# Layer norm, gated decay linear attention, and a routed LoRA layer

A Trainium2 kernel in Tile, and a series of changes to it. Each change is traced through the code, then its result is given.

The kernel normalises 1024 tokens, routes and computes a LoRA expert layer, and projects q, k, v and gate through two nested levels of seven-product matrix multiplication: 112 rounds of seven products, at most one product per slot k of the main loop. Each finished (head, batch) pair becomes one of 64 `attend` generators, whose eight steps are advanced by the `later` table and by `stages`, while Pool's `encode` prepares operands two rounds ahead. From the first q/k round to the end of the drain, `manual_schedule` keeps PE, Activation, DVE, Pool and SP in written order; everywhere else ready work may be reordered. After the loop a drain finishes the last items while the output projection begins from `gated` tiles and scaled `wo` weights. The gated results travel through the DRAM tiles `g_kept`, stored by `attend` and read back by `load_gated`.

## The inputs

The reference program's inputs, by name, type and shape:

~~~text
L0_attn_hidden_states: float32 [2, 512, 512]
L0_attn_qkv_w: float32 [12288, 512]
L0_attn_out_w: float32 [512, 4096]
L0_attn_gate_w: float32 [4096, 512]
L0_attn_norm_w: float32 [4096]
L0_ffn_W_base: float32 [512, 512]
L0_ffn_b_base: float32 [512]
L0_ffn_W_router: float32 [8, 512]
L0_ffn_A: float32 [8, 16, 512]
L0_ffn_B: float32 [8, 512, 16]
~~~

## The kernel

This version passes the check below.

~~~python
from collections import defaultdict
from contextlib import ExitStack
import numpy as np
import concourse.bass as bass
import concourse.tile as tile
from concourse import mybir
from concourse._compat import with_exitstack
from concourse.masks import make_identity
F32 = mybir.dt.float32
AF = mybir.ActivationFunctionType
ALU = mybir.AluOpType
AX = mybir.AxisListType
PSUM = bass.MemoryType.PSUM
DRAM = bass.MemoryType.DRAM
P = 128
B, S, HID = 2, 512, 512
H, D = 32, 128
KC = HID // P
TB = S // P
NT = B * TB
HG = 4
NG = H // HG
NP = H // 2
NE, R = 8, 16
ER = NE * R
SCALING = 32 / R
EPS = 1e-5
LOWEST = -3.0e38
SLOPE = (1 / 2 ** (8 / H)) ** (np.arange(H) + 1.0) * (1.0 - 1 / (32 - 1 + 1e-5) + 1e-5)
BLOCK_DECAY = [float(x) for x in np.exp(-SLOPE * P).astype(np.float32)]
@with_exitstack
def attn_moe_kernel(ctx: ExitStack, tc: tile.TileContext, x, qk_w, v_w, gate_w, out_w, norm_w,
                    decay, base_w, base_b, router_a_w, lora_b, out):
    nc = tc.nc
    dram = ctx.enter_context(tc.tile_pool(name="dram", bufs=1, space=DRAM))
    keep = ctx.enter_context(tc.tile_pool(name="keep", bufs=1))
    ps = ctx.enter_context(tc.tile_pool(name="ps", bufs=1, space=PSUM))
    attention = ctx.enter_context(ExitStack())
    work = attention.enter_context(tc.tile_pool(name="work", bufs=1))
    projections = ctx.enter_context(ExitStack())
    def right(name):
        return projections.enter_context(tc.tile_pool(name=name, bufs=1, side="right"))
    seeded = [ps.tile([P, 512], F32, tag=f"sd{i}", name=f"sd{i}") for i in range(3)]
    banks = {"fr": 2, "sc": 2, "at": 1}
    def bank(tag):
        return ps.tile([P, 512], F32, tag=tag, name=f"ps_{tag}", bufs=banks[tag])
    RING = {"qk": (2, 5), "v": (1, 5), "gate": (1, 3), "scores": (1, 3), "gT": (1, 2), "sq": (1, 1)}
    def ring(tag, shape=None):
        n, bufs = RING[tag]
        return work.tile(shape or [P, n * 512], F32, tag=tag, name=tag, bufs=bufs)
    def mm(o, lhsT, rhs, start, stop):
        nc.tensor.matmul(o, lhsT, rhs, start=start, stop=stop)
    ssq = [keep.tile([P, S], F32, tag=f"ssq{b}", name=f"ssq{b}") for b in range(B)]
    ident = keep.tile([P, P], F32, tag="ident", name="ident")
    ones = keep.tile([P, 1], F32, tag="ones", name="ones")
    nw = keep.tile([P, H], F32, tag="nw", name="nw")
    g_kept = [dram.tile([P, 2, 2, B, S // 2], F32, tag=f"g_kept{p}", name=f"g_kept{p}") for p in range(NP)]
    v_kept, gate_kept = ([dram.tile([P, 2, HG, B, S], F32, tag=f"{n}_kept{i}", name=f"{n}_kept{i}")
                          for i in range(NG // 2)] for n in ("v", "gate"))
    x_kept, x_base = (dram.tile([P, NT, HID], F32, tag=n, name=n) for n in ("x_kept", "x_base"))
    routed = dram.tile([P, NT, NE + ER], F32, tag="routed", name="routed")
    def inv_sqrt(sp, mean_sq, n, name, scale=None):
        a = sp.tile([P, n], F32, tag=f"{name}a", name=f"{name}a")
        y = sp.tile([P, n], F32, tag=f"{name}y", name=f"{name}y")
        z = sp.tile([P, n], F32, tag=f"{name}z", name=f"{name}z")
        if scale is None:
            nc.vector.tensor_scalar_add(a, mean_sq, EPS)
        else:
            nc.vector.tensor_scalar(a, mean_sq, scale, EPS, ALU.mult, ALU.add)
        nc.scalar.activation(z, a, AF.Sqrt)
        nc.vector.reciprocal(y, z)
        nc.vector.tensor_tensor(z, y, y, ALU.mult)
        nc.vector.tensor_tensor(z, z, a, ALU.mult)
        nc.vector.tensor_scalar(z, z, -0.5, 1.5, ALU.mult, ALU.add)
        nc.vector.tensor_tensor(y, y, z, ALU.mult)
        return y
    xs = right("xs")
    aw = right("aw")
    VG = 2 * (NG // 2)
    NSET = VG + NG
    blocks, sums2, operand = {}, {}, {}
    def kind(n):
        return 2 if n >= VG else n % 2
    def load_block(n, fo, ko):
        t = blocks[n, fo, ko] = aw.tile([P, 2, 2, 256], F32, tag="raw", name="raw", bufs=5)
        ks = slice(2 * ko, 2 * ko + 2)
        for i in range(2):
            if kind(n) == 0:
                nc.sync.dma_start(t[:, i], v_w[n - n % 2 + i][:, ks, fo * 256 : (fo + 1) * 256])
            elif kind(n) == 1:
                h = 4 * (n - n % 2) + 4 * i + 2 * fo
                nc.sync.dma_start(t[:, i], gate_w[h : h + 2, :, ks, :].rearrange("f p k d -> p f (k d)"))
            else:
                nc.sync.dma_start(t[:, :, i, :],
                                  qk_w[4 * (n - VG) + 2 * fo + i][:, :, ks, :].rearrange("p u k d -> p u (k d)"))
    def inner(n, block, fi, ki):
        x_, y_ = (ki, fi) if kind(n) == 0 else (fi, ki)
        return block[:, :, x_, y_ * P : (y_ + 1) * P]
    def encode(n, q):
        def outer(k, a, b, op):
            t = sums2[n, k] = aw.tile([P, 2, 2, 256], F32, tag="s", name="s", bufs=3)
            nc.gpsimd.tensor_tensor(t, a, b, op)
        b = {(i, j): blocks.get((n, i, j)) for i in range(2) for j in range(2)}
        if q == 6:
            outer(1, b[1, 0], b[1, 1], ALU.add)
            yield
            outer(2, sums2[n, 1], b[0, 0], ALU.subtract)
            yield
        elif q == 7:
            outer(3, b[0, 0], b[1, 0], ALU.subtract)
        elif q == 3:
            t = sums2[n, 4] = sums2[n, 2]
            nc.gpsimd.tensor_tensor(t, b[0, 1], t, ALU.subtract)
        for _ in range(1 if q == 6 else 3):
            yield
        block = {1: b[0, 0], 2: b[0, 1], 3: sums2.get((n, 4)), 4: b[1, 1], 5: sums2.get((n, 1)),
                 6: sums2.get((n, 2)), 7: sums2.get((n, 3))}[q]
        a11, a12, a21, a22 = (inner(n, block, i, j) for i in range(2) for j in range(2))
        e = aw.tile([P, 4, 2, P], F32, tag="e", name="e", bufs=3)
        nc.gpsimd.tensor_tensor(e[:, 0], a21, a22, ALU.add)
        yield
        nc.gpsimd.tensor_tensor(e[:, 1], e[:, 0], a11, ALU.subtract)
        yield
        nc.gpsimd.tensor_tensor(e[:, 2], a11, a21, ALU.subtract)
        yield
        nc.gpsimd.tensor_tensor(e[:, 3], a12, e[:, 1], ALU.subtract)
        operand[n, q] = {1: a11, 2: a12, 3: e[:, 3], 4: a22, 5: e[:, 0], 6: e[:, 1], 7: e[:, 2]}
    rounds = []
    for n in range(NSET):
        start = {0: [(0, 1), (1, 1), (0, 6)], 1: [(0, 4), (1, 6)]}.get(n, [(n, 1), (n - 1, 4), (n, 6)])
        rounds += start + [(n, q) for q in (2, 5, 7, 3)]
    rounds.append((NSET - 1, 4))
    xnT = xs.tile([P, KC, S], F32, tag="xnT", name="xnT")
    b22 = xs.tile([P, 2, S], F32, tag="b22", name="b22")
    xsum = [xs.tile([P, 2, S], F32, tag=f"xsum{i}", name=f"xsum{i}") for i in range(4)]
    xt = [xs.tile([P, 4, S // 2], F32, tag=f"xt{q}", name=f"xt{q}") for q in range(1, 8)]
    b11, b21 = xnT[:, 0:2], xnT[:, 2:4]
    b12 = ring("qk", [P, 2, S])
    with tc.tile_pool(name="setup", bufs=1, side="right") as sp:
        x_sb = [sp.tile([P, HID], F32, tag=f"x{t}", name=f"x{t}") for t in range(NT)]
        make_identity(nc, ident)
        nc.gpsimd.memset(ones, 1.0)
        wra = sp.tile([P, KC, NE + ER], F32, tag="wra", name="wra")
        wbase = sp.tile([P, KC, HID], F32, tag="wbase", name="wbase")
        for t in range(NT):
            nc.sync.dma_start(x_sb[t], x[t * P : (t + 1) * P, :])
            if t == 2:
                nc.sync.dma_start(wra, router_a_w)
        load_block(0, 0, 0)
        nc.sync.dma_start(wbase, base_w)
        for fo, ko in ((1, 0), (1, 1), (0, 1)):
            load_block(0, fo, ko)
        load_block(1, 0, 0)
        nc.sync.dma_start(nw, norm_w)
        for i in range(2):
            for _ in encode(*rounds[i]):
                pass
        nc.gpsimd.tensor_scalar(nw, nw, 0.5, None, ALU.mult)
        def tokens(t, c):
            b, tt = divmod(t, TB)
            of = slice(tt * P, (tt + 1) * P)
            return xnT[:, c, of] if b == 0 else b12[:, c, of] if c < 2 else b22[:, c - 2, of]
        ra_sb = sp.tile([P, NT, NE + ER], F32, tag="ra_sb", name="ra_sb")
        stats = sp.tile([P, NT, 6], F32, tag="stats", name="stats")
        mv = sp.tile([P, NT, 2], F32, tag="mv", name="mv")
        for g, ts in enumerate(((0,), (1, 2), (3, 4, 5), (6, 7))):
            for t in ts:
                nc.vector.bn_stats(stats[:, t, :], x_sb[t])
                nc.vector.bn_aggr(mv[:, t, :], stats[:, t, :])
            rstd = inv_sqrt(sp, mv[:, ts[0] : ts[-1] + 1, 1], len(ts), f"ln{g}")
            for i, t in enumerate(ts):
                b, tt = divmod(t, TB)
                of = slice(tt * P, (tt + 1) * P)
                xn = ring("gate")
                nc.vector.tensor_scalar(xn, x_sb[t], mv[:, t, 0:1], rstd[:, i : i + 1],
                                        ALU.subtract, ALU.mult)
                tp = bank("fr")
                for c in range(KC):
                    nc.tensor.transpose(tp[:, c * P : (c + 1) * P], xn[:, c * P : (c + 1) * P], ident)
                tp = tp.rearrange("p (c s) -> p c s", c=KC)
                if b == 0:
                    nc.scalar.copy(xnT[:, :, of], tp)
                else:
                    nc.scalar.copy(b12[:, :, of], tp[:, 0:2])
                    nc.scalar.copy(b22[:, :, of], tp[:, 2:4])
                ra = bank("sc")
                for c in range(KC):
                    mm(ra[:, : NE + ER], tokens(t, c), wra[:, c, :], c == 0, c == KC - 1)
                nc.scalar.copy(ra_sb[:, t, :], ra[:, : NE + ER])
        nc.sync.dma_start(routed, ra_sb)
        nc.vector.tensor_tensor(xsum[0], b12, b11, ALU.subtract)
        nc.vector.tensor_tensor(xsum[1], b22, xsum[0], ALU.subtract)
        nc.vector.tensor_tensor(xsum[2], b22, b12, ALU.subtract)
        nc.vector.tensor_tensor(xsum[3], b21, xsum[1], ALU.subtract)
        xo = dict(zip(range(1, 8), (b11, b21, b22, xsum[3], xsum[0], xsum[1], xsum[2])))
        HB = S // 2
        for q in (1, 6, 2, 5, 7, 3, 4):
            i11, i12, i21, i22 = (xo[q][:, c, j * HB : (j + 1) * HB] for c in range(2) for j in range(2))
            t = xt[q - 1]
            nc.vector.tensor_tensor(t[:, 0], i12, i11, ALU.subtract)
            nc.vector.tensor_tensor(t[:, 1], i22, t[:, 0], ALU.subtract)
            nc.vector.tensor_tensor(t[:, 2], i22, i12, ALU.subtract)
            nc.vector.tensor_tensor(t[:, 3], i21, t[:, 1], ALU.subtract)
        for t in range(NT):
            bp = seeded[t % 3]
            for c in range(KC):
                mm(bp, tokens(t, c), wbase[:, c, :], c == 0, c == KC - 1)
            o = ring("scores")
            nc.scalar.copy(o, bp)
            nc.sync.dma_start(x_base[:, t, :], o)
    aw2 = right("aw2")
    state_of = {}
    outer_sums = {}
    def temp(tag):
        return aw2.tile([P, 512], F32, tag=tag, name=tag, bufs=1 if tag.endswith("2") else 2)
    def inner_product(o, r, i, first):
        n, q = rounds[r]
        a = operand[n, q][i]
        x_ = {1: xo[q][:, 0, :HB], 2: xo[q][:, 1, :HB], 3: xo[q][:, 1, HB:], 4: xt[q - 1][:, 3],
              5: xt[q - 1][:, 0], 6: xt[q - 1][:, 1], 7: xt[q - 1][:, 2]}[i]
        for u in range(2):
            if kind(n) == 0:
                nc.tensor.matmul(o.rearrange("p (g j d) -> p j g d", g=2, j=2)[:, u], x_[:, u * P : (u + 1) * P],
                                 a, start=first and u == 0, stop=True, skip_group_check=True)
            else:
                nc.tensor.matmul(o[:, u * HB : (u + 1) * HB], a[:, u], x_, start=first and u == 0, stop=True,
                                 skip_group_check=True)
    ADDED = {1: [(None, "x1")], 6: [("x1", "u2")], 5: [("u2", "u4")], 7: [("u2", "u3"), ("u4", (1, 1))],
             2: [("x1", (0, 0))], 3: [("u4", (0, 1))], 4: [("u3", (1, 0))]}
    qk = {}
    def place(n, fo, to, ij):
        fi, ti = divmod(ij, 2)
        if kind(n) < 2:
            return ring("v")
        item = 4 * (n - VG) + 2 * fo + fi, to
        if item not in qk:
            qk[item] = ring("qk", [P, 2, S])
        return qk[item][:, :, ti * HB : (ti + 1) * HB]
    def result(n, fo, to, ij, v):
        fi, ti = divmod(ij, 2)
        if kind(n) == 1:
            nc.scalar.activation(v, v, AF.Tanh, scale=0.5)
        else:
            nc.scalar.activation(v, v, AF.Silu)
        if kind(n) < 2:
            kept = (v_kept, gate_kept)[kind(n)][n // 2]
            nc.sync.dma_start(kept[:, :, 2 * fo + fi, to, ti * HB : (ti + 1) * HB],
                              v.rearrange("p (u y) -> p u y", u=2))
        elif ij in (1, 2):
            complete((4 * (n - VG) + 2 * fo + fi, to))
    def after(r, i):
        n, q = rounds[r]
        st = state_of[r]
        adds = ADDED[q]
        def put(ij, v, more):
            for (_, to), t in zip(adds, more):
                new = isinstance(to, str)
                o = outer_sums[n, to][ij] if new else place(n, *to, ij)
                def halves(t):
                    return t.rearrange("p (u y) -> p u y", u=2) if len(o.shape) == 3 else t
                if t is None:
                    nc.scalar.copy(o, v)
                else:
                    nc.vector.tensor_tensor(o, halves(v), halves(t), ALU.add)
                if not new:
                    result(n, *to, ij, o)
        def addends(ij):
            return [outer_sums[n, src][ij] if src else None for src, _ in adds]
        def taken(tag, v, ij):
            got = []
            for j, t in enumerate(addends(ij)):
                o = temp(tag + "2" * j)
                if t is None:
                    nc.scalar.copy(o, v)
                else:
                    nc.vector.tensor_tensor(o, v, t, ALU.add)
                got.append(o)
            return got
        if i == 1:
            st["pb"] = seeded[0]
            nc.scalar.copy(st["pb"], st["pa"])
        elif i == 5:
            if len(adds) == 1:
                st["y"] = taken("y", st["pc"], 3)
            else:
                st["y"] = temp("y")
                nc.scalar.copy(st["y"], st["pc"])
        elif i == 2:
            put(0, st["pa"], addends(0))
        elif i == 6:
            st["pd"] = seeded[1 + r % 2]
            nc.scalar.copy(st["pd"], st["pb"])
            st["w"] = taken("w", st["pb"], 1)
        elif i == 3:
            put(1, st["pc"], st["w"])
        elif i == 7:
            if len(adds) == 1:
                put(3, st["pd"], st["y"])
            else:
                c = temp("w2")
                nc.vector.tensor_tensor(c, st["pd"], st["y"], ALU.add)
                put(3, c, addends(3))
        elif i == 4:
            put(2, st["pd"], addends(2))
    moe = {}
    def route():
        f = work.tile([P, 4, NT, NE], F32, tag="squares", name="squares", bufs=2)
        g = work.tile([P, 8, NT], F32, tag="kd", name="kd", bufs=2)
        lg, prio, hit1, hit2 = (f[:, i] for i in range(4))
        c1, m2, c2, w1, w2 = (g[:, i] for i in range(5))
        hl = moe["hl"] = ring("qk", [P, NT, NE, R])
        nc.sync.dma_start(lg, routed[:, :, :NE])
        nc.sync.dma_start(hl, routed[:, :, NE:].rearrange("p t (e r) -> p t e r", e=NE))
        for e in range(NE):
            nc.gpsimd.memset(prio[:, :, e : e + 1], float(NE - e))
        def wide(v):
            return v.unsqueeze(2).to_broadcast([P, NT, NE])
        def largest(m, c, hit):
            nc.vector.tensor_reduce(m, lg, AX.X, ALU.max)
            nc.vector.tensor_tensor(hit, lg, wide(m), ALU.is_equal)
            nc.vector.tensor_tensor(hit, hit, prio, ALU.mult)
            nc.vector.tensor_reduce(c, hit, AX.X, ALU.max)
            nc.vector.tensor_tensor(hit, hit, wide(c), ALU.is_equal)
        m1 = temp("w")[:, :NT]
        largest(m1, c1, hit1)
        nc.vector.scalar_tensor_tensor(lg, hit1, LOWEST, lg, ALU.mult, ALU.add)
        largest(m2, c2, hit2)
        nc.vector.tensor_tensor(w2, m1, m2, ALU.subtract)
        nc.scalar.activation(w2, w2, AF.Tanh, scale=0.5)
        nc.vector.tensor_scalar(w1, w2, SCALING / 2, SCALING / 2, ALU.mult, ALU.add)
        nc.vector.tensor_scalar(w2, w2, -SCALING / 2, SCALING / 2, ALU.mult, ALU.add)
        nc.vector.tensor_tensor(hit1, hit1, wide(w1), ALU.mult)
        nc.vector.tensor_tensor(hit2, hit2, wide(w2), ALU.mult)
        nc.vector.tensor_tensor(hit1, hit1, hit2, ALU.add)
        hl = hl.rearrange("p t e r -> p (t e) r")
        nc.vector.tensor_tensor(hl, hl, hit1.rearrange("p t e -> p (t e)").unsqueeze(2).to_broadcast([P, NT * NE, R]),
                                ALU.mult)
    def transpose_experts():
        hT = moe["hT"] = ring("qk", [P, NT, P])
        moe["wlb"], moe["bias"] = ring("scores"), ring("scores")
        nc.sync.dma_start(moe["wlb"], lora_b)
        nc.sync.dma_start(moe["bias"], base_b.partition_broadcast(P))
        for q in range(2):
            tp = bank("at")
            for i in range(4):
                nc.tensor.transpose(tp[:, i * P : (i + 1) * P],
                                    moe["hl"][:, q * 4 + i].rearrange("p e r -> p (e r)"), ident)
            nc.scalar.copy(hT[:, 4 * q : 4 * q + 4, :], tp.rearrange("p (t n) -> p t n", t=4))
    def experts(t):
        o, x_ = ring("gate"), ring("gate")
        nc.sync.dma_start(o, x_base[:, t, :])
        nc.sync.dma_start(x_, x[t * P : (t + 1) * P, :])
        nc.gpsimd.tensor_tensor(o, o, moe["bias"], ALU.add)
        nc.gpsimd.tensor_tensor(o, o, x_, ALU.add)
        lp = bank("at")
        mm(lp, moe["hT"][:, t, :], moe["wlb"], True, True)
        nc.vector.tensor_tensor(o, o, lp, ALU.add)
        nc.sync.dma_start(x_kept[:, t, :], o)
    later = defaultdict(list)
    ready = {}
    items = []
    now = [0]
    seen = set()
    def complete(item):
        items.append(item)
        g = running[len(items) - 1] = attend(*item)
        ready[len(items) - 1] = now[0] + 4
        for slots in (2, 3, 6):
            later[now[0] + slots].append(g)
    def attend(head, b):
        s_, u, f = head // 8, head // HG % 2, head % HG
        q, k = qk[head, b][:, 0], qk.pop((head, b))[:, 1]
        squares = work.tile([P, 4, TB - 1, 32], F32, tag="squares", name="squares", bufs=2)
        nc.vector.transpose(squares.rearrange("p c j d -> p j c d"), k[:, : (TB - 1) * P])
        yield
        kept = dram.tile([P, 4, TB - 1, 32], F32, tag="k_kept", name="k_kept", bufs=3)
        nc.sync.dma_start(kept, squares)
        mask = work.tile([P, 2, P], F32, tag="mask", name="mask", bufs=3)
        nc.sync.dma_start(mask[:, 0, :], decay[head][:, :P])
        nc.sync.dma_start(mask[:, 1, :], decay[head][P - 1, P : 2 * P].partition_broadcast(P))
        yield
        kt = work.tile([P, 4, TB - 1, 32], F32, tag="kt", name="kt", bufs=2)
        for c in range(4):
            nc.sync.dma_start(kt[32 * c : 32 * c + 32], kept[:, c].rearrange("(a i) j d -> i a j d", a=4))
        v = ring("v")
        nc.sync.dma_start(v, v_kept[s_][:, u, f, b, :])
        yield
        pc = bank("sc")
        for j in range(TB):
            mm(pc[:, j * P : (j + 1) * P], k[:, j * P : (j + 1) * P], q[:, j * P : (j + 1) * P], True, True)
        sc = ring("scores", [P, TB, P])
        nc.vector.tensor_tensor(sc, pc.rearrange("p (j n) -> p j n", j=TB),
                                mask[:, 0, :].unsqueeze(1).to_broadcast([P, TB, P]), ALU.mult)
        qd = work.tile([P, TB - 1, P], F32, tag="qd", name="qd", bufs=3)
        nc.gpsimd.tensor_tensor(qd, q[:, P:].rearrange("p (j n) -> p j n", j=TB - 1),
                                mask[:, 1, :].unsqueeze(1).to_broadcast([P, TB - 1, P]), ALU.mult)
        gate = ring("gate")
        nc.sync.dma_start(gate, gate_kept[s_][:, u, f, b, :])
        yield
        kd = work.tile([P, TB - 1, P], F32, tag="kd", name="kd", bufs=2)
        nc.scalar.activation(kd.rearrange("p j (a d) -> p a j d", a=4), kt, AF.Copy,
                             scale=mask[:, 0, P - 1 : P])
        yield
        pu = bank("sc")
        for j in range(TB - 1):
            mm(pu[:, j * P : (j + 1) * P], kd[:, j, :], v[:, j * P : (j + 1) * P], True, True)
        state = work.tile([P, TB - 1, D], F32, tag="state", name="state", bufs=2)
        nc.vector.tensor_copy(state[:, 0, :], pu[:, :P])
        for j in range(1, TB - 1):
            nc.vector.scalar_tensor_tensor(state[:, j, :], state[:, j - 1, :], BLOCK_DECAY[head],
                                           pu[:, j * P : (j + 1) * P], ALU.mult, ALU.add)
        yield
        pa = bank("at")
        for j in range(TB):
            o = pa[:, j * P : (j + 1) * P]
            mm(o, v[:, j * P : (j + 1) * P], sc[:, j, :], True, j == 0)
            if j:
                mm(o, state[:, j - 1, :], qd[:, j - 1, :], False, True)
        if b not in seen:
            seen.add(b)
            nc.scalar.activation(ssq[b], pa, AF.Square)
        else:
            sq = ring("sq")
            nc.scalar.activation(sq, pa, AF.Square)
            nc.gpsimd.tensor_tensor(ssq[b], ssq[b], sq, ALU.add)
        gT = ring("gT")
        nc.vector.scalar_tensor_tensor(gT, gate, 1.0, pa, ALU.add, ALU.mult)
        yield
        nc.sync.dma_start(g_kept[head // 2][:, :, head % 2, b, :], gT.rearrange("p (f s) -> p f s", f=2))
        yield
    running = {}
    ITEMS = H * B
    def stages():
        for i in range(ITEMS + 2):
            if i < ITEMS:
                while i not in ready or ready[i] > now[0]:
                    yield None
                next(running[i])
            if 1 <= i <= ITEMS:
                next(running[i - 1])
            if i < ITEMS:
                yield True
            if 1 <= i <= ITEMS:
                next(running[i - 1])
                yield True
            if i >= 2:
                next(running[i - 2])
                later[now[0] + 2].append(running[i - 2])
                yield True
    stage = stages()
    SLOTS = ((0, 1), (0, 5), (0, 2), (1, 7), (0, 6), (0, 3), (1, 4))
    credit = 0.0
    in_order = ctx.enter_context(ExitStack())
    for k in range(7 * len(rounds) + 7):
        now[0] = k
        r0, m = divmod(k, 7)
        if m == 0:
            if r0 < len(rounds) and rounds[r0] == (VG, 1):
                in_order.enter_context(tc.manual_schedule(engines={getattr(mybir.EngineType, e) for e in (
                    "PE", "Activation", "DVE", "Pool", "SP")}))
            if r0 == 2:
                route()
            if r0 == 5:
                transpose_experts()
            if r0 in range(8, 8 + 3 * NT, 3):
                experts((r0 - 8) // 3)
            if r0 + 2 < len(rounds):
                coming = encode(*rounds[r0 + 2])
            if r0 < len(rounds):
                n, q = rounds[r0]
                state_of[r0] = {}
                for _, to in ADDED[q]:
                    if to == "u3":
                        outer_sums[n, to] = outer_sums[n, "u2"]
                    elif isinstance(to, str):
                        if (n, q) == (1, 1):
                            t = [ring("qk", [P, 2, 512]) for _ in range(2)]
                            outer_sums[n, to] = [t[ij // 2][:, ij % 2] for ij in range(4)]
                        else:
                            t = aw2.tile([P, 4, 512], F32, tag="sum", name="sum", bufs=3)
                            outer_sums[n, to] = [t[:, ij] for ij in range(4)]
                if n + 1 < NSET:
                    for fo, ko in {5: ((0, 0),), 7: ((1, 0), (1, 1)), 3: ((0, 1),)}.get(q, ()):
                        if (n + 1, fo, ko) not in blocks:
                            load_block(n + 1, fo, ko)
        for g in later.pop(k, ()):
            next(g)
        back, i = SLOTS[m]
        r = r0 - back
        if 0 <= r < len(rounds):
            st = state_of[r]
            if i in (1, 5):
                st["pa" if i == 1 else "pc"] = bank("fr" if kind(rounds[r][0]) == 2 or i == 1 else "sc")
            inner_product(st[{1: "pa", 2: "pa", 5: "pc", 3: "pc", 6: "pb", 7: "pd", 4: "pd"}[i]], r, i, i in (1, 5))
            after(r, i)
        if r0 + 2 < len(rounds):
            next(coming, None)
        if items:
            credit = min(credit + 24 / 49, 1.5)
            if credit >= 1 and next(stage):
                credit -= 1
    projections.close()
    HT, HO = S // 2, HID // 2
    gated_pool = right("gated_pool")
    w_o, gated, gsum, wsum = {}, {}, {}, {}
    FIRST, LAST = (1, 6, 5, 7), (2, 3, 4)
    def load_out_w(p):
        g, h = divmod(2 * p, HG)
        w = gated_pool.tile([P, 2, HID], F32, tag=f"wo{p}", name="wo")
        nc.sync.dma_start(w, out_w[g][:, h : h + 2, :])
        for j in range(2):
            nc.scalar.activation(w[:, j, :], w[:, j, :], AF.Copy, scale=nw[:, 2 * p + j : 2 * p + j + 1])
        w_o[p] = w
    def load_gated(f, p):
        gated[f, p] = gated_pool.tile([P, 2, B, HT], F32, tag="gated", name="gated", bufs=4)
        nc.sync.dma_start(gated[f, p], g_kept[p][:, f])
    def operands(f, p):
        a = gated[f, p]
        s = gsum[f, p] = gated_pool.tile([P, 4, HT], F32, tag="gsum", name="gsum", bufs=3)
        nc.vector.tensor_tensor(s[:, 0], a[:, 0, 1], a[:, 1, 1], ALU.add)
        nc.vector.tensor_tensor(s[:, 1], s[:, 0], a[:, 0, 0], ALU.subtract)
        nc.vector.tensor_tensor(s[:, 2], a[:, 0, 0], a[:, 0, 1], ALU.subtract)
        nc.vector.tensor_tensor(s[:, 3], a[:, 1, 0], s[:, 1], ALU.subtract)
        w = w_o[p]
        b11, b12, b21, b22 = w[:, 0, :HO], w[:, 0, HO:], w[:, 1, :HO], w[:, 1, HO:]
        t = wsum[f, p] = gated_pool.tile([P, 4, HO], F32, tag="wsum", name="wsum", bufs=3)
        nc.gpsimd.tensor_tensor(t[:, 0], b12, b11, ALU.subtract)
        nc.gpsimd.tensor_tensor(t[:, 1], b22, t[:, 0], ALU.subtract)
        nc.gpsimd.tensor_tensor(t[:, 2], b22, b12, ALU.subtract)
        nc.gpsimd.tensor_tensor(t[:, 3], b21, t[:, 1], ALU.subtract)
    def out_product(f, p, n, sums):
        a, s, w, t = gated[f, p], gsum[f, p], w_o[p], wsum[f, p]
        l, r = {1: (a[:, 0, 0], w[:, 0, :HO]), 2: (a[:, 1, 0], w[:, 1, :HO]), 3: (s[:, 3], w[:, 1, HO:]),
                4: (a[:, 1, 1], t[:, 3]), 5: (s[:, 0], t[:, 0]), 6: (s[:, 1], t[:, 1]),
                7: (s[:, 2], t[:, 2])}[n]
        for i in range(2):
            nc.tensor.matmul(sums[n][:, i * HO : (i + 1) * HO], l[:, i * P : (i + 1) * P], r,
                             start=p == 0 and i == 0, stop=p == NP - 1, skip_group_check=True)
    EARLY = 3
    sums = [{}, {}]
    early = iter([(i, n) for i in range(EARLY) for n in FIRST])
    def pass_on():
        for k in sorted(later):
            for g in later.pop(k):
                next(g)
    last = later.pop(max(later))
    pass_on()
    now[0] += 4
    left = 0
    for s_ in stage:
        left += 1
        if left == 4:
            for g in last:
                next(g)
        if left == 3:
            for i in range(EARLY):
                load_gated(0, i)
                load_out_w(i)
            load_out_w(EARLY)
            sums[0].update({1: bank("fr"), 6: bank("fr"), 5: seeded[0], 7: seeded[1]})
        if 7 <= left < 7 + EARLY:
            operands(0, left - 7)
        if left >= 8:
            for e in [next(early, None), next(early, None)]:
                if e:
                    out_product(0, *e, sums[0])
        if left > 1:
            pass_on()
    pass_on()
    for e in early:
        out_product(0, *e, sums[0])
    in_order.close()
    attention.close()
    late = ctx.enter_context(tc.tile_pool(name="late", bufs=1))
    pr = bank("at")
    sums[0][2], sums[0][3], sums[0][4] = bank("sc"), bank("sc"), seeded[2]
    load_gated(0, EARLY)
    load_out_w(EARLY + 1)
    for i in range(EARLY):
        for n in LAST:
            out_product(0, i, n, sums[0])
        if i == 0:
            rms = []
            for b in range(B):
                for tt in range(TB):
                    mm(pr[:, b * TB + tt : b * TB + tt + 1], ssq[b][:, tt * P : (tt + 1) * P], ones, True, True)
            rms = inv_sqrt(late, pr[:, : B * TB], B * TB, "rms", 1.0 / (H * D))
    x_back = late.tile([P, NT, HID], F32, tag="x_back", name="x_back")
    todo = [(0, p) for p in range(EARLY, NP)] + [(1, p) for p in range(NP)]
    HELD = 3
    def finish(f, n, b, half, u, v):
        y = late.tile([P, 2, HO], F32, tag=f"y{n}", name=f"y{n}")
        for i in range(2):
            t = b * TB + 2 * f + i
            nc.vector.scalar_tensor_tensor(y[:, i], u[:, i * HO : (i + 1) * HO], rms[:, t : t + 1],
                                           x_back[:, t, half * HO : (half + 1) * HO], ALU.mult, ALU.add)
        for i in range(2):
            t = b * TB + 2 * f + i
            nc.vector.scalar_tensor_tensor(y[:, i], v[:, i * HO : (i + 1) * HO], rms[:, t : t + 1],
                                           y[:, i], ALU.mult, ALU.add)
            nc.sync.dma_start(out[t * P : (t + 1) * P, half * HO : (half + 1) * HO], y[:, i])
    def whole(n):
        return late.tile([P, 2 * HO], F32, tag=n, name=n)
    def first_results(f):
        m = sums[f]
        p1, p5, u2, u3, u4 = (whole(n) for n in ("p1", "p5", "u2", "u3", "u4"))
        nc.scalar.copy(p1, m[1])
        nc.vector.tensor_tensor(u2, m[6], p1, ALU.add)
        nc.scalar.copy(p5, m[5])
        nc.vector.tensor_tensor(u3, m[7], u2, ALU.add)
        nc.vector.tensor_tensor(u4, u2, p5, ALU.add)
        return p1, p5, u3, u4
    for i, (f, p) in enumerate(todo):
        if i + 1 < len(todo):
            load_gated(*todo[i + 1])
        if f == 0:
            if p + 2 < NP:
                load_out_w(p + 2)
            if p == NP // 2:
                nc.sync.dma_start(x_back, x_kept)
        if (f, p) == (1, 0):
            sums[1][1] = bank("at")
            sums[1][6], sums[1][5], sums[1][7], sums[1][4] = bank("fr"), bank("fr"), seeded[0], seeded[1]
            sums[1][2], sums[1][3] = bank("sc"), bank("sc")
        operands(f, p)
        for n in FIRST + (LAST if f == 0 or p < NP - HELD else ()):
            out_product(f, p, n, sums[f])
        if (f, p) == (0, NP - 1):
            p1, p5, u3, u4 = first_results(0)
            finish(0, 1, 0, 0, p1, sums[0][2])
            finish(0, 2, 0, 1, u4, sums[0][3])
            finish(0, 3, 1, 0, u3, sums[0][4])
            finish(0, 4, 1, 1, u3, p5)
    for n in LAST:
        for p in range(NP - HELD, NP):
            out_product(1, p, n, sums[1])
        if n == 2:
            p1, p5, u3, u4 = first_results(1)
            finish(1, 4, 1, 1, u3, p5)
            finish(1, 1, 0, 0, p1, sums[1][2])
        else:
            finish(1, n, *((0, 1, u4) if n == 3 else (1, 0, u3)), sums[1][n])
def _decay():
    base = 1.0 / 2.0 ** (8.0 / H)
    slope = base ** (np.arange(H) + 1.0) * (1.0 - 1 / (32 - 1 + 1e-5) + 1e-5)
    dist = np.arange(S)[None, :] - np.arange(P)[:, None]
    table = np.where(dist >= 0, np.exp(-slope[:, None, None] * np.maximum(dist, 0)), 0.0)
    return table.astype(np.float32)
def _chunked(w):
    return w.reshape(w.shape[0], KC, P).transpose(2, 1, 0)
def kernel(**inputs):
    import concourse.bacc as bacc
    from concourse.bass_utils import run_bass_kernel_spmd
    a = {n.removeprefix("L0_"): np.asarray(v) for n, v in inputs.items()}
    qkv = a["attn_qkv_w"].reshape(H, 3, D, KC, P)
    router_a = np.concatenate([a["ffn_W_router"], a["ffn_A"].reshape(ER, HID)], axis=0)
    laid = {
        "x": a["attn_hidden_states"].reshape(B * S, HID),
        "qk_w": qkv[:, :2].transpose(0, 4, 1, 3, 2),
        "v_w": qkv[:, 2].reshape(NG, HG, D, KC, P).transpose(0, 4, 3, 1, 2).reshape(NG, P, KC, HG * D),
        "gate_w": a["attn_gate_w"].reshape(H, D, KC, P).transpose(0, 3, 2, 1),
        "out_w": a["attn_out_w"].reshape(HID, NG, HG, D).transpose(1, 3, 2, 0),
        "norm_w": a["attn_norm_w"].reshape(H, D).transpose(1, 0),
        "decay": _decay(),
        "base_w": _chunked(a["ffn_W_base"]),
        "base_b": a["ffn_b_base"],
        "router_a_w": _chunked(router_a),
        "lora_b": a["ffn_B"].transpose(0, 2, 1).reshape(ER, HID),
    }
    nc = bacc.Bacc("TRN2", target_bir_lowering=False, num_devices=1)
    arrays, args = {}, []
    for name, v in laid.items():
        v = np.ascontiguousarray(v)
        arrays[f"in_{name}"] = v
        args.append(nc.dram_tensor(f"in_{name}", v.shape, mybir.dt.from_np(v.dtype), kind="ExternalInput").ap())
    args.append(nc.dram_tensor("out_0", (B * S, HID), F32, kind="ExternalOutput").ap())
    with tile.TileContext(nc) as tc:
        attn_moe_kernel(tc, *args)
    r = run_bass_kernel_spmd(nc, [arrays], core_ids=[0])
    return r.results[0]["out_0"].reshape(B, S, HID)
~~~

## The check

Each version is built for the chip and then run in the instruction-level simulator with its race detector on. The run must end, and the outputs must be finite and agree with the reference within bounds. A version can fail by a data race (a PSUM bank conflict among them), a semaphore race, a deadlock, NaN or inf, wrong values, a read of memory that it has not written, or a refusal by the build. The simulator fills memory that was never written with NaN and refuses most reads of bytes that still belong to an earlier tile. Tile gives a tile its slot at its first write; tiles of one tag take their slots in the order in which the code first writes them, while other ready work may be reordered; a deadlock over slots is found when the kernel is built.

## Change 1, to the kernel above

~~~diff
--- before.py
+++ after.py
@@ -543,24 +543,20 @@
         for k in sorted(later):
             for g in later.pop(k):
                 next(g)
-    last = later.pop(max(later))
     pass_on()
     now[0] += 4
+    for i in range(EARLY):
+        load_gated(0, i)
+        load_out_w(i)
+    load_out_w(EARLY)
     left = 0
     for s_ in stage:
         left += 1
-        if left == 4:
-            for g in last:
-                next(g)
-        if left == 3:
-            for i in range(EARLY):
-                load_gated(0, i)
-                load_out_w(i)
-            load_out_w(EARLY)
+        if left == 5:
             sums[0].update({1: bank("fr"), 6: bank("fr"), 5: seeded[0], 7: seeded[1]})
-        if 7 <= left < 7 + EARLY:
-            operands(0, left - 7)
-        if left >= 8:
+        if 5 <= left < 5 + EARLY:
+            operands(0, left - 5)
+        if left >= 7:
             for e in [next(early, None), next(early, None)]:
                 if e:
                     out_product(0, *e, sums[0])
~~~

The change drops `last`, finishes all pending `attend` steps before the drain, moves the first `load_gated` and `load_out_w` calls ahead of it, and shifts the early output products. Two things are to be checked: whether the last `kt` and `v` loads get slots without waiting on Activation work queued behind the `wo` scalings, and whether `seeded` and `fr` banks are free when `sums[0]` takes them.

The main loop ends at k = 790 with `stage` just past item 58's seventh step. Item 60 loaded `kt` at k = 782 and item 61 at 788; item 62 asks for a tile at 789, and the tag has `bufs=2`. Its slot comes free when item 60's `kd` activation has read `kt`, and the drain's first `stage` step makes that call. `v` has five slots, and item 62 takes item 57's, read at 783.

Activation and SP both stand in `manual_schedule`, so each keeps the written order. Four `load_out_w` calls now put eight scalings ahead of item 60's `kd`. The first scaling waits for its `wo` load; on SP that load stands behind item 62's `kt` load; that load waits for item 60's `kd`; that `kd` stands behind the scaling. The circle is closed.

The banks play no part. Round 111 last reads its `fr` tiles at k = 779 and 782 and `seeded[0]` at 781, and round 110 reads `seeded[1]` at 783, all ahead of `if left == 5:`. Both `kt` slots stay held, and no order exists for the build.

Verdict: it deadlocks.

Result: the version deadlocked.

~~~text
DeadlockException: Deadlock detected!
Tile kt_8030 (needed by I-8031, InstDMACopy from kernel.py::384) is waiting for a slot of tag 'kt' (without tag= or offset=, a tile's tag is its name) of pool 'work' (bufs=2); all of that tag's slots are held by kt_7954, kt_8023.
If the tiles on a line above must be live at the same time, raise bufs= for their tag or give some of them another tag.
  line 673, in kernel: with tile.TileContext(nc) as tc:
~~~

## Change 2, to the kernel above

~~~diff
--- before.py
+++ after.py
@@ -365,8 +365,8 @@
         items.append(item)
         g = running[len(items) - 1] = attend(*item)
         ready[len(items) - 1] = now[0] + 4
-        for slots in (2, 3, 6):
-            later[now[0] + slots].append(g)
+        later[now[0] + 2].append(g)
+        later[now[0] + 6].append(g)
     def attend(head, b):
         s_, u, f = head // 8, head // HG % 2, head % HG
         q, k = qk[head, b][:, 0], qk.pop((head, b))[:, 1]
@@ -499,6 +499,7 @@
             credit = min(credit + 24 / 49, 1.5)
             if credit >= 1 and next(stage):
                 credit -= 1
+    in_order.close()
     projections.close()
     HT, HO = S // 2, HID // 2
     gated_pool = right("gated_pool")
@@ -543,24 +544,20 @@
         for k in sorted(later):
             for g in later.pop(k):
                 next(g)
-    last = later.pop(max(later))
     pass_on()
     now[0] += 4
+    for i in range(EARLY):
+        load_gated(0, i)
+        load_out_w(i)
+    load_out_w(EARLY)
     left = 0
     for s_ in stage:
         left += 1
-        if left == 4:
-            for g in last:
-                next(g)
-        if left == 3:
-            for i in range(EARLY):
-                load_gated(0, i)
-                load_out_w(i)
-            load_out_w(EARLY)
+        if left == 5:
             sums[0].update({1: bank("fr"), 6: bank("fr"), 5: seeded[0], 7: seeded[1]})
-        if 7 <= left < 7 + EARLY:
-            operands(0, left - 7)
-        if left >= 8:
+        if 5 <= left < 5 + EARLY:
+            operands(0, left - 5)
+        if left >= 7:
             for e in [next(early, None), next(early, None)]:
                 if e:
                     out_product(0, *e, sums[0])
@@ -569,7 +566,6 @@
     pass_on()
     for e in early:
         out_product(0, *e, sums[0])
-    in_order.close()
     attention.close()
     late = ctx.enter_context(tc.tile_pool(name="late", bufs=1))
     pr = bank("at")
~~~

The change schedules two `later` steps per item instead of three, closes `in_order` before the drain, and brings the tail's loads and products forward. Two things are to be checked: whether every `attend` generator still reaches its `g_kept` store before `load_gated` reads it, and whether the drain, scheduled without manual order, gets its `kt`, `v` and `gated` slots without a cycle.

`attend` has eight yields: after the `squares` transpose, the `mask` loads, the `kt` and `v` loads, the `gate` load, `kd`, `state`, `gT`, and last the `g_kept` store. `stages` calls `next` on an item four times and then appends it to `later` for one more call. `complete` now appends it twice instead of three times, which makes seven calls. The seventh returns at the yield behind `gT`, so the `g_kept` line after it is issued for none of the 64 items.

`in_order.close()` stands ahead of the first `load_out_w`, so no `kd` of the drain is held behind a `wo` scaling. Each `kd` gives back a `kt` slot, each `pa` gives back a `v` slot, and `gated` takes three of its four. No circle forms there.

The first reader is `load_gated(0, 0)`, which copies `g_kept[0][:, 0]`: 128 x 2 x 2 x 256 elements. Not one of them was written, so all of them arrive as the NaN fill; a chip would read whatever HBM held.

Verdict: it produces NaN or inf.

Result: the version produced NaN or inf.

~~~text
NonfiniteError: g_kept0_74 has 131072 nan elements, 100%
~~~

## Change 3, to the kernel above

~~~diff
--- before.py
+++ after.py
@@ -111,18 +111,13 @@
         elif q == 3:
             t = sums2[n, 4] = sums2[n, 2]
             nc.gpsimd.tensor_tensor(t, b[0, 1], t, ALU.subtract)
-        for _ in range(1 if q == 6 else 3):
-            yield
         block = {1: b[0, 0], 2: b[0, 1], 3: sums2.get((n, 4)), 4: b[1, 1], 5: sums2.get((n, 1)),
                  6: sums2.get((n, 2)), 7: sums2.get((n, 3))}[q]
         a11, a12, a21, a22 = (inner(n, block, i, j) for i in range(2) for j in range(2))
         e = aw.tile([P, 4, 2, P], F32, tag="e", name="e", bufs=3)
         nc.gpsimd.tensor_tensor(e[:, 0], a21, a22, ALU.add)
-        yield
         nc.gpsimd.tensor_tensor(e[:, 1], e[:, 0], a11, ALU.subtract)
-        yield
         nc.gpsimd.tensor_tensor(e[:, 2], a11, a21, ALU.subtract)
-        yield
         nc.gpsimd.tensor_tensor(e[:, 3], a12, e[:, 1], ALU.subtract)
         operand[n, q] = {1: a11, 2: a12, 3: e[:, 3], 4: a22, 5: e[:, 0], 6: e[:, 1], 7: e[:, 2]}
     rounds = []
@@ -252,59 +247,56 @@
         n, q = rounds[r]
         st = state_of[r]
         adds = ADDED[q]
-        def put(ij, v, more):
-            for (_, to), t in zip(adds, more):
-                new = isinstance(to, str)
-                o = outer_sums[n, to][ij] if new else place(n, *to, ij)
+        one = len(adds) == 1 and adds[0][0] is not None
+        def out_of(ij, v, more=None):
+            for src, to in adds:
+                if isinstance(to, str):
+                    o = outer_sums[n, to][ij]
+                else:
+                    o = place(n, *to, ij)
                 def halves(t):
                     return t.rearrange("p (u y) -> p u y", u=2) if len(o.shape) == 3 else t
-                if t is None:
+                if more is not None and (src is None or one):
+                    nc.vector.tensor_tensor(o, halves(v), halves(more), ALU.add)
+                elif src is None:
                     nc.scalar.copy(o, v)
                 else:
-                    nc.vector.tensor_tensor(o, halves(v), halves(t), ALU.add)
-                if not new:
+                    nc.vector.tensor_tensor(o, halves(v), halves(outer_sums[n, src][ij]), ALU.add)
+                if not isinstance(to, str):
                     result(n, *to, ij, o)
-        def addends(ij):
-            return [outer_sums[n, src][ij] if src else None for src, _ in adds]
+        def summed(v, more):
+            if len(adds) == 1:
+                return v, more
+            c = temp("c")
+            nc.vector.tensor_tensor(c, v, more, ALU.add)
+            return c, None
         def taken(tag, v, ij):
-            got = []
-            for j, t in enumerate(addends(ij)):
-                o = temp(tag + "2" * j)
-                if t is None:
-                    nc.scalar.copy(o, v)
-                else:
-                    nc.vector.tensor_tensor(o, v, t, ALU.add)
-                got.append(o)
-            return got
+            o = temp(tag)
+            if one:
+                nc.vector.tensor_tensor(o, v, outer_sums[n, adds[0][0]][ij], ALU.add)
+            else:
+                nc.scalar.copy(o, v)
+            return o
         if i == 1:
             st["pb"] = seeded[0]
             nc.scalar.copy(st["pb"], st["pa"])
         elif i == 5:
-            if len(adds) == 1:
-                st["y"] = taken("y", st["pc"], 3)
-            else:
-                st["y"] = temp("y")
-                nc.scalar.copy(st["y"], st["pc"])
+            st["y"] = taken("y", st["pc"], 3)
         elif i == 2:
-            put(0, st["pa"], addends(0))
+            out_of(0, st["pa"])
         elif i == 6:
             st["pd"] = seeded[1 + r % 2]
             nc.scalar.copy(st["pd"], st["pb"])
             st["w"] = taken("w", st["pb"], 1)
         elif i == 3:
-            put(1, st["pc"], st["w"])
+            out_of(1, *summed(st["pc"], st["w"]))
         elif i == 7:
-            if len(adds) == 1:
-                put(3, st["pd"], st["y"])
-            else:
-                c = temp("w2")
-                nc.vector.tensor_tensor(c, st["pd"], st["y"], ALU.add)
-                put(3, c, addends(3))
+            out_of(3, *summed(st["pd"], st["y"]))
         elif i == 4:
-            put(2, st["pd"], addends(2))
+            out_of(2, st["pd"])
     moe = {}
     def route():
-        f = work.tile([P, 4, NT, NE], F32, tag="squares", name="squares", bufs=2)
+        f = work.tile([P, 4, NT, NE], F32, tag="squares", name="squares", bufs=1)
         g = work.tile([P, 8, NT], F32, tag="kd", name="kd", bufs=2)
         lg, prio, hit1, hit2 = (f[:, i] for i in range(4))
         c1, m2, c2, w1, w2 = (g[:, i] for i in range(5))
@@ -365,8 +357,8 @@
         items.append(item)
         g = running[len(items) - 1] = attend(*item)
         ready[len(items) - 1] = now[0] + 4
-        for slots in (2, 3, 6):
-            later[now[0] + slots].append(g)
+        later[now[0] + 2].append(g)
+        later[now[0] + 6].append(g)
     def attend(head, b):
         s_, u, f = head // 8, head // HG % 2, head % HG
         q, k = qk[head, b][:, 0], qk.pop((head, b))[:, 1]
@@ -457,7 +449,7 @@
         if m == 0:
             if r0 < len(rounds) and rounds[r0] == (VG, 1):
                 in_order.enter_context(tc.manual_schedule(engines={getattr(mybir.EngineType, e) for e in (
-                    "PE", "Activation", "DVE", "Pool", "SP")}))
+                    "PE","DVE", "Pool", "SP")}))
             if r0 == 2:
                 route()
             if r0 == 5:
@@ -543,24 +535,20 @@
         for k in sorted(later):
             for g in later.pop(k):
                 next(g)
-    last = later.pop(max(later))
     pass_on()
     now[0] += 4
+    for i in range(EARLY):
+        load_gated(0, i)
+        load_out_w(i)
+    load_out_w(EARLY)
     left = 0
     for s_ in stage:
         left += 1
-        if left == 4:
-            for g in last:
-                next(g)
-        if left == 3:
-            for i in range(EARLY):
-                load_gated(0, i)
-                load_out_w(i)
-            load_out_w(EARLY)
+        if left == 5:
             sums[0].update({1: bank("fr"), 6: bank("fr"), 5: seeded[0], 7: seeded[1]})
-        if 7 <= left < 7 + EARLY:
-            operands(0, left - 7)
-        if left >= 8:
+        if 5 <= left < 5 + EARLY:
+            operands(0, left - 5)
+        if left >= 7:
             for e in [next(early, None), next(early, None)]:
                 if e:
                     out_product(0, *e, sums[0])
~~~

The change compacts `encode`, rewrites `after` around `out_of` and `summed`, gives `route`'s `squares` one buffer, schedules two `later` steps, frees Activation from manual order, and moves tail work earlier. Two things are to be checked: whether `out_of`, `summed` and `taken` form the same sums for every `ADDED` entry, and whether every `attend` generator reaches its `g_kept` store.

At ij 0 and 2, `out_of` adds `outer_sums[n, src][ij]`, or copies when `src` is None. At ij 1 and 3, a single entry with a source has it added in `taken`, and `out_of` adds the other product; q == 1 copies and then adds; q == 7 forms `c` once and adds `u2` and `u4` to it. Every `ADDED` entry receives the same terms as before.

`complete` appends an item twice, `stages` calls it four times and appends it once more: seven `next` calls against eight yields. No item would issue its `g_kept` store. That fault shows only once data moves.

The slot count of `squares` is met first. `route`, at `r0 == 2` (k = 14), takes the tag from `work` with `bufs=1`. Item 0 completes at k = 411, and at k = 413 its first step takes the same tag from the same pool with `bufs=2`. Tiles of one tag share one set of slots, which cannot number both one and two. The `tile` call is refused during tracing, before anything is scheduled or run.

Verdict: the build refuses it.

Result: the version was refused by the build.

~~~text
AssertionError: In a pool, same tags must have the same bufs, align_bytes and offset, but bufs 2 != 1 or align_bytes 32 != 32 or offset None != None for squares
  line 666, in kernel: attn_moe_kernel(tc, *args)
  line 479, in attn_moe_kernel: next(g)
  line 365, in attend: squares = work.tile([P, 4, TB - 1, 32], F32, tag="squares", name="squares", bufs=2)
~~~

## Change 4, to the kernel above

~~~diff
--- before.py
+++ after.py
@@ -111,18 +111,13 @@
         elif q == 3:
             t = sums2[n, 4] = sums2[n, 2]
             nc.gpsimd.tensor_tensor(t, b[0, 1], t, ALU.subtract)
-        for _ in range(1 if q == 6 else 3):
-            yield
         block = {1: b[0, 0], 2: b[0, 1], 3: sums2.get((n, 4)), 4: b[1, 1], 5: sums2.get((n, 1)),
                  6: sums2.get((n, 2)), 7: sums2.get((n, 3))}[q]
         a11, a12, a21, a22 = (inner(n, block, i, j) for i in range(2) for j in range(2))
         e = aw.tile([P, 4, 2, P], F32, tag="e", name="e", bufs=3)
         nc.gpsimd.tensor_tensor(e[:, 0], a21, a22, ALU.add)
-        yield
         nc.gpsimd.tensor_tensor(e[:, 1], e[:, 0], a11, ALU.subtract)
-        yield
         nc.gpsimd.tensor_tensor(e[:, 2], a11, a21, ALU.subtract)
-        yield
         nc.gpsimd.tensor_tensor(e[:, 3], a12, e[:, 1], ALU.subtract)
         operand[n, q] = {1: a11, 2: a12, 3: e[:, 3], 4: a22, 5: e[:, 0], 6: e[:, 1], 7: e[:, 2]}
     rounds = []
~~~

The change removes the pacing yields from `encode`, so all four writes to an `e` tile are issued in one step. Two things are to be checked: whether the `e` write's wait for older products, now later in the code, closes no cycle with in-order Pool, and whether the `qd` and `ssq` operations queued behind it still release `qk` and `sq` in time.

The tag `e` has three slots, so round r's tile needs the slot of round r - 3, whose last reader is product 7 at m = 3 of r0 = r - 2. The `e` writes now stand at m = 0 of that r0, or m = 2 for q == 6, so in-order Pool may wait for a product up to three slots further on. PE reaches it without Pool's later work: the products of r0 use operands encoded at r0 - 2, and `pa` reads a `qd` written at least 14 slots before. `next(coming, None)` accepts the exhausted generator.

A `qk` tile's first write follows the `qd` that releases its slot by at least 12 slots; the tightest is item 62 at k = 780 against item 57's `qd` at 768. `sq` has one slot, and each `Square` follows the previous item's Pool add by six slots or more. Both gaps exceed three, so the Pool work needed before product 7 stands ahead of the waiting `e` write. Ahead of round `(VG, 1)` no manual order applies, and a waiting write holds up no other Pool work that is ready.

Verdict: it passes the check.

Result: the version passed the check.

## Change 5, to the kernel above

~~~diff
--- before.py
+++ after.py
@@ -499,6 +499,7 @@
             credit = min(credit + 24 / 49, 1.5)
             if credit >= 1 and next(stage):
                 credit -= 1
+    in_order.close()
     projections.close()
     HT, HO = S // 2, HID // 2
     gated_pool = right("gated_pool")
@@ -543,24 +544,20 @@
         for k in sorted(later):
             for g in later.pop(k):
                 next(g)
-    last = later.pop(max(later))
     pass_on()
     now[0] += 4
+    for i in range(EARLY):
+        load_gated(0, i)
+        load_out_w(i)
+    load_out_w(EARLY)
     left = 0
     for s_ in stage:
         left += 1
-        if left == 4:
-            for g in last:
-                next(g)
-        if left == 3:
-            for i in range(EARLY):
-                load_gated(0, i)
-                load_out_w(i)
-            load_out_w(EARLY)
+        if left == 5:
             sums[0].update({1: bank("fr"), 6: bank("fr"), 5: seeded[0], 7: seeded[1]})
-        if 7 <= left < 7 + EARLY:
-            operands(0, left - 7)
-        if left >= 8:
+        if 5 <= left < 5 + EARLY:
+            operands(0, left - 5)
+        if left >= 7:
             for e in [next(early, None), next(early, None)]:
                 if e:
                     out_product(0, *e, sums[0])
@@ -569,7 +566,6 @@
     pass_on()
     for e in early:
         out_product(0, *e, sums[0])
-    in_order.close()
     attention.close()
     late = ctx.enter_context(tc.tile_pool(name="late", bufs=1))
     pr = bank("at")
~~~

The change closes `in_order` before the drain, drops `last`, and moves the first `load_gated`, `load_out_w`, `operands` and output products earlier. Two things are to be checked: whether the drain's `kt`, `v`, `gated` and `wo` tiles get their slots without a cycle under free scheduling, and whether `sums[0]` starts in `seeded` and `fr` banks only after their last projection reads.

When the loop ends, items 60 and 61 hold the two `kt` slots, and item 62's load from k = 789 waits for item 60's `kd`. `in_order.close()` now precedes the drain and the eight `wo` scalings, so a ready `kd` may run ahead of a scaling. Item 60's `kd` is ready: its `kt` was loaded from k = 782, and item 58's `pu` read out its own slot at 781. It frees item 62's `kt`; item 61's `kd` frees item 63's, whose third step `pass_on` runs. Item 63's `v` takes item 58's slot, read at 789. `gated` uses three of four slots and each `wo` has its own tag.

Round 111 last reads its `fr` tiles at k = 779 and 782 and `seeded[0]` at 781; round 110 reads `seeded[1]` at 783. All stand ahead of `if left == 5:`, so the new sums start after them. `operands` run at left 5, 6 and 7, and the twelve early products follow from left 7 to 12, each behind its operands. Every item still gets eight `next` calls.

Verdict: it passes the check.

Result: the version passed the check.

## Change 6, on top of change 5

~~~diff
--- before.py
+++ after.py
@@ -44,7 +44,7 @@
     banks = {"fr": 2, "sc": 2, "at": 1}
     def bank(tag):
         return ps.tile([P, 512], F32, tag=tag, name=f"ps_{tag}", bufs=banks[tag])
-    RING = {"qk": (2, 5), "v": (1, 5), "gate": (1, 3), "scores": (1, 3), "gT": (1, 2), "sq": (1, 1)}
+    RING = {"qk": (2, 4), "v": (1, 5), "gate": (1, 4), "scores": (1, 3), "gT": (1, 2), "sq": (1, 1)}
     def ring(tag, shape=None):
         n, bufs = RING[tag]
         return work.tile(shape or [P, n * 512], F32, tag=tag, name=tag, bufs=bufs)
@@ -103,9 +103,7 @@
         b = {(i, j): blocks.get((n, i, j)) for i in range(2) for j in range(2)}
         if q == 6:
             outer(1, b[1, 0], b[1, 1], ALU.add)
-            yield
             outer(2, sums2[n, 1], b[0, 0], ALU.subtract)
-            yield
         elif q == 7:
             outer(3, b[0, 0], b[1, 0], ALU.subtract)
         elif q == 3:
@@ -457,7 +455,7 @@
         if m == 0:
             if r0 < len(rounds) and rounds[r0] == (VG, 1):
                 in_order.enter_context(tc.manual_schedule(engines={getattr(mybir.EngineType, e) for e in (
-                    "PE", "Activation", "DVE", "Pool", "SP")}))
+                    "PE", "Activation", "DVE", "Pool")}))
             if r0 == 2:
                 route()
             if r0 == 5:
@@ -499,7 +497,6 @@
             credit = min(credit + 24 / 49, 1.5)
             if credit >= 1 and next(stage):
                 credit -= 1
-    in_order.close()
     projections.close()
     HT, HO = S // 2, HID // 2
     gated_pool = right("gated_pool")
@@ -566,6 +563,7 @@
     pass_on()
     for e in early:
         out_product(0, *e, sums[0])
+    in_order.close()
     attention.close()
     late = ctx.enter_context(tc.tile_pool(name="late", bufs=1))
     pr = bank("at")
~~~

The change sets `qk` and `gate` to four buffers, joins the `q == 6` outer sums, takes SP out of the manual schedule, and closes `in_order` after the drain again. Two things are to be checked: whether four `qk` slots suffice for the in-order engines without a cycle, and whether in-order Activation's `wo` scalings receive their loads while `kt` loads wait for slots.

With four `qk` slots, item i's first write waits for item i - 4's `pc` and `qd`. Items 4 to 7 first write at k = 430, 437, 443 and 451, after reads issued at 417, 425, 431 and 438. Items 8 to 11 first write 15 slots or more after the reads of items 4 to 7. Later sets repeat this 49 slots on; the last three, at 779, 780 and 787, follow reads at 768, 774 and 781. Every release stands ahead in written order. In manual order, the joined `outer` writes find two of three `s` slots already read out, and the `e` write at m = 1 waits only for product 7 at m = 3, which needs no Pool work behind it.

Item 62's `kt` load from k = 789 waits for item 60's `kd`, which in-order Activation keeps behind eight `wo` scalings. SP has left the set, so the `wo` loads, each with its own tag, may be issued ahead of that waiting load. Their bytes come free through projection work up to k = 790. The scalings run, item 60's `kd` frees item 62's slot, and item 61's frees item 63's. The `kd` readers of items 62 and 63 stand behind both on Activation.

Verdict: it passes the check.

Result: the version passed the check.
